# A change to a kernel

A Trainium2 kernel in Tile. Each change is traced through the code before it is run; then its result is given, and at the end why.

## The inputs

From the reference program:

~~~python
kernel_name = 'mk_adaln_ffn_d1_seqx_r4_637a3e'
_drawn_inputs = setup_inputs
def setup_inputs(seed: int=0):
    np.random.seed(seed)
    _w = jnp.asarray
    def _rec_inputs():
        import jax
        import jax.numpy as jnp
        _rk = jax.random.key(seed)
        x = -0.000125 + 0.9999 * jax.random.normal(jax.random.fold_in(_rk, 1), (32, 64, 256), jnp.float32)
        _lenS = 64 - jax.random.randint(jax.random.fold_in(_rk, 7), (32,), 0, max(1, 64 // 4) + 1, jnp.int32)
        _lenS2 = 64 - jax.random.randint(jax.random.fold_in(_rk, 8), (32,), 0, max(1, 64 // 4) + 1, jnp.int32)
        cond_1024 = jax.random.uniform(jax.random.fold_in(_rk, 11), (32, 256), jnp.float32, 0.0, 0.999927)
        return (x, cond_1024)
    x, cond_1024 = _rec_inputs()
    def _L0_cond_setup():
        import jax, jax.numpy as jnp
        import numpy as np
        DT = 0.001
        key = jax.random.key(seed)
        k1, k2 = jax.random.split(key)
        inputs = jax.random.normal(k1, (16, 512, 256), dtype=jnp.float32)
        initial_state = jax.random.uniform(k2, (16, 256), dtype=jnp.float32)
        return {'inputs': inputs, 'initial_state': initial_state}
    _L0_cond_all = _L0_cond_setup()
    _L0_cond_in = {k: v for k, v in _L0_cond_all.items() if k in ()}
    del _L0_cond_all
    def _L0_ffn_setup():
        import jax, jax.numpy as jnp
        import numpy as np
        HID, FFN, E, K = (256, 1024, 8, 2)
        CAP_FACTOR = 1.25
        key = jax.random.key(seed)
        k1, k2, k3, k4 = jax.random.split(key, 4)
        B, T = (4, 512)
        x = jax.random.normal(k1, (B, T, HID), dtype=jnp.float32)
        router_w = jax.random.normal(k2, (E, HID), dtype=jnp.float32) * 0.02
        w1 = jax.random.normal(k3, (E, HID, FFN), dtype=jnp.float32) * 0.02
        w2 = jax.random.normal(k4, (E, FFN, HID), dtype=jnp.float32) * 0.02
        return {'x': x, 'router_w': router_w, 'w1': w1, 'w2': w2}
    _L0_ffn_all = _L0_ffn_setup()
    _L0_ffn_in = {k: v for k, v in _L0_ffn_all.items() if k in ('router_w', 'w1', 'w2')}
    del _L0_ffn_all
    return {'x': x, 'cond_1024': cond_1024, 'L0_ffn_router_w': _L0_ffn_in['router_w'], 'L0_ffn_w1': _L0_ffn_in['w1'], 'L0_ffn_w2': _L0_ffn_in['w2']}
def setup_inputs(seed=0):
    import zlib
    import numpy as np
    out = dict(_drawn_inputs(seed))
    spreads = {}
    factors = {}
    for name, (base, spread) in spreads.items():
        noise = np.random.default_rng([zlib.crc32(name.encode()), seed]).standard_normal(out[name].shape)
        drawn = base * np.exp(spread * noise) if base else spread * noise
        out[name] = jnp.asarray(drawn.astype(out[name].dtype))
    for name, factor in factors.items():
        out[name] = (out[name] * factor).astype(out[name].dtype)
    return out
~~~

## The kernel

This version passes the check below. Parts that the changes do not touch are left out, as marked.

~~~python
from contextlib import ExitStack
import concourse.bass as bass
# ... lines 3 to 10 stand in the diff
ALU = mybir.AluOpType
AX = mybir.AxisListType
PSUM = bass.MemoryType.PSUM
DT = 0.001
# ... lines 15 to 20 stand in the diff
    tc: tile.TileContext,
    x: bass.AP,
    cond: bass.AP,
    router_w: bass.AP,
    w1: bass.AP,
    w2: bass.AP,
    out: bass.AP,
):
    nc = tc.nc
# ... lines 30 to 87 stand in the diff
    iota_t = iota_f("iota_t", [P, NT], [[1, NT]])
# ... lines 89 to 98 stand in the diff
        ps_c = s1.enter_context(tc.tile_pool(name="ps_c", bufs=2, space=PSUM))
        ps_t = s1.enter_context(tc.tile_pool(name="ps_t", bufs=2, space=PSUM))
        ps_1 = s1.enter_context(tc.tile_pool(name="ps_1", bufs=1, space=PSUM))
        initT = big.tile([P, HC, B], F32, name="initT")
# ... lines 103 to 109 stand in the diff
            nc.vector.tensor_copy(rwT[:, c, :], tp[:, :E])
        lg_ps = ps_1.tile([P, NB, E], F32, name="lg_ps")
        for g in range(NG):
            rates = work.tile([P, GB, H], F32, name="rates")
            nc.vector.tensor_scalar(
                rates, x_sb[:, g * GB : (g + 1) * GB, :], 0.0, DT, ALU.max, ALU.mult
            )
            spk = work.tile([P, HC, GB * P], F32, name="spk")
            for c in range(HC):
                cs = ps_c.tile([P, BG, T], F32, name="cs")
                csf = cs.rearrange("p b t -> p (b t)")
                for i in range(GB):
                    nc.tensor.matmul(
                        csf[:, i * P : (i + 1) * P],
                        rates[:, i, c * P : (c + 1) * P],
                        trib,
                        start=True,
                        stop=True,
                    )
                ini = initT[:, c, g * BG : (g + 1) * BG].unsqueeze(2)
                acc = work.tile([P, BG, T + 1], F32, name="acc")
                nc.vector.tensor_copy(acc[:, :, 0:1], ini)
                nc.vector.tensor_tensor(acc[:, :, 1:], cs, ini.to_broadcast([P, BG, T]), ALU.add)
                rnd = work.tile([P, BG, T + 1], I32, name="rnd")
                nc.vector.tensor_copy(rnd, acc)
                above = work.tile([P, BG, T + 1], F32, name="above")
                nc.vector.tensor_tensor(above, rnd, acc, ALU.is_gt)
                fl = acc
                nc.vector.tensor_tensor(fl, rnd, above, ALU.subtract)
                nc.vector.tensor_tensor(
                    spk[:, c, :].rearrange("p (b t) -> p b t", t=T),
                    fl[:, :, 1:],
                    fl[:, :, :T],
                    ALU.subtract,
                )
                nc.scalar.mul(spk[:, c, :], spk[:, c, :], INV_DT)
            spt = work.tile([P, GB, H], F32, name="spt")
            for i in range(GB):
                for c in range(HC):
                    nc.tensor.matmul(
                        lg_ps[:, g * GB + i, :],
                        spk[:, c, i * P : (i + 1) * P],
                        rwT[:, c, :],
                        start=(c == 0),
                        stop=(c == HC - 1),
                    )
                tp = ps_t.tile([P, 512], F32, tag="tp", name=f"tps{g}_{i}")
                for c in range(HC):
                    nc.tensor.transpose(
                        tp[:, c * P : (c + 1) * P], spk[:, c, i * P : (i + 1) * P], ident
                    )
                nc.scalar.copy(spt[:, i, :], tp[:, :H])
            nc.scalar.dma_start(
                spk_dram[g * GB * P : (g + 1) * GB * P, :].rearrange("(i p) h -> p i h", p=P), spt
            )
        def bc(ap, n):
            return ap.unsqueeze(2).to_broadcast([P, ap.shape[1], n])
        pr = big.tile([P, NB, E], F32, name="pr")
        red = big.tile([P, NB], F32, name="red")
        nc.vector.tensor_reduce(red, lg_ps, AX.X, ALU.max)
        nc.vector.tensor_tensor(pr, lg_ps, bc(red, E), ALU.subtract)
        nc.scalar.activation(pr, pr, AF.Exp)
        nc.vector.tensor_reduce(red, pr, AX.X, ALU.add)
        nc.vector.reciprocal(red, red)
        nc.vector.tensor_tensor(pr, pr, bc(red, E), ALU.mult)
        prf = pr.rearrange("p b e -> p (b e)")
        nc.vector.scalar_tensor_tensor(prf, prf, TINY, prf, ALU.is_ge, ALU.mult)
        oh = big.tile([P, K, NB, E], F32, name="oh")
        top = big.tile([P, K, NB], F32, name="top")
        tmp = big.tile([P, NB, E], F32, name="tmp")
        rev_bc = rev_e.unsqueeze(1).to_broadcast([P, NB, E])
        for k in range(K):
            nc.vector.tensor_reduce(top[:, k, :], pr, AX.X, ALU.max)
            nc.vector.tensor_tensor(tmp, pr, bc(top[:, k, :], E), ALU.is_equal)
            nc.vector.tensor_tensor(tmp, tmp, rev_bc, ALU.mult)
            nc.vector.tensor_reduce(red, tmp, AX.X, ALU.max)
            nc.vector.tensor_tensor(oh[:, k], tmp, bc(red, E), ALU.is_equal)
            if k < K - 1:
                ohf = oh[:, k].rearrange("p b e -> p (b e)")
                nc.vector.scalar_tensor_tensor(prf, ohf, -2.0, prf, ALU.mult, ALU.add)
        nc.vector.tensor_tensor(red, top[:, 0, :], top[:, 1, :], ALU.add)
        nc.vector.reciprocal(red, red)
        nc.vector.tensor_tensor(top, top, red.unsqueeze(1).to_broadcast([P, K, NB]), ALU.mult)
        ohf = oh.rearrange("p k b e -> p (k b e)")
        cum_ps = ps_1.tile([P, K * NB * E], F32, name="cum_ps")
        nc.tensor.matmul(cum_ps, tri, ohf, start=True, stop=True)
        tot_ps = ps_1.tile([P, K, NB, E], F32, name="tot_ps")
        nc.tensor.matmul(
            tot_ps.rearrange("p k b e -> p (k b e)"), ones, ohf, start=True, stop=True
        )
        tot = big.tile([P, K, NB, E], F32, name="tot")
        nc.vector.tensor_copy(tot, tot_ps)
        sums = tot
        d = 1
        while d < NB:
            nxt = big.tile([P, K, NB, E], F32, name=f"sums{d}")
            for k in range(K):
                nc.vector.tensor_copy(nxt[:, k, :d], sums[:, k, :d])
                nc.vector.tensor_tensor(nxt[:, k, d:], sums[:, k, d:], sums[:, k, : NB - d], ALU.add)
            sums, d = nxt, 2 * d
        pos = big.tile([P, K, NB, E], F32, name="pos")
        posf = pos.rearrange("p k b e -> p (k b e)")
        nc.vector.tensor_tensor(posf, sums.rearrange("p k b e -> p (k b e)"), tot.rearrange("p k b e -> p (k b e)"), ALU.subtract)
        nc.vector.tensor_tensor(posf, cum_ps, posf, ALU.add)
        nc.vector.tensor_tensor(posf, posf, ohf, ALU.mult)
        place = big.tile([P, K * NB], F32, name="place")
        nc.vector.tensor_reduce(place, pos.rearrange("p k b e -> p (k b) e"), AX.X, ALU.add)
        keep = big.tile([P, K * NB], F32, name="keep")
        nc.vector.tensor_scalar(keep, place, float(CAP), None, ALU.is_le)
        nc.vector.tensor_tensor(
            gate.rearrange("p k b -> p (k b)"), top.rearrange("p k b -> p (k b)"), keep, ALU.mult
        )
        kept = big.tile([P, K, E], F32, name="kept")
        nc.vector.tensor_scalar(kept, sums[:, :, NB - 1, :], float(CAP), None, ALU.min)
        rows = big.tile([P, E], F32, name="rows")
        nc.vector.tensor_tensor(rows, kept[:, 0, :], kept[:, 1, :], ALU.add)
        over = big.tile([P, E, MAXT], F32, name="over")
        nc.vector.tensor_tensor(
            over, bc(rows, MAXT), iota_x.unsqueeze(1).to_broadcast([P, E, MAXT]), ALU.is_gt
        )
        ntile = big.tile([P, E], F32, name="ntile")
        nc.vector.tensor_reduce(ntile, over, AX.X, ALU.add)
# ... lines 232 to 238 left out
        base = big.tile([P, K, E], F32, name="base")
# ... lines 240 to 268 left out
        hit = big.tile([P, K * NB, NT], F32, name="hit")
# ... lines 270 to 273 left out
        for j in range(K * NB):
            i = j % NB
            sel = work.tile([P, P], F32, name="sel")
# ... lines 277 to 283 left out
    with ExitStack() as s2:
        xp = s2.enter_context(tc.tile_pool(name="xp", bufs=4))
        hp = s2.enter_context(tc.tile_pool(name="hp", bufs=2))
# ... lines 287 to 289 left out
        ps_ht = s2.enter_context(tc.tile_pool(name="ps_ht", bufs=2, space=PSUM))
        ps_y = s2.enter_context(tc.tile_pool(name="ps_y", bufs=2, space=PSUM))
        def first(t):
            xg = xp.tile([P, H], F32, name="xg")
            nc.gpsimd.indirect_dma_start(
                out=xg,
                out_offset=None,
                in_=spk_dram[:, :],
                in_offset=bass.IndirectOffsetOnAxis(ap=idx_u[:, t : t + 1], axis=0),
            )
            off = nc.values_load(
                off_i[0:1, t : t + 1],
                engines=[mybir.EngineType.PE],
                min_val=0,
                max_val=(E - 1) * WE,
                skip_runtime_bounds_check_because="the expert's index is clamped to E - 1",
# ... lines 306 to 324 left out
        def second(t, off, h):
            ht = hp.tile([P, FC, P], F32, name="ht")
            for f in range(FF // 512):
                ht_ps = ps_ht.tile([P, 4, P], F32, name="ht_ps")
                for j in range(4):
                    fc = 4 * f + j
                    nc.tensor.transpose(ht_ps[:, j, :], h[:, fc * P : (fc + 1) * P], ident)
                nc.vector.tensor_copy(ht[:, 4 * f : 4 * f + 4, :], ht_ps)
            y_ps = ps_y.tile([P, H], F32, name="y_ps")
            for fc in range(FC):
                nc.tensor.matmul(
                    y_ps,
                    ht[:, fc, :],
                    w2_sb[:, bass.ds(off + fc * H, H)],
                    start=(fc == 0),
                    stop=(fc == FC - 1),
                )
            y = yp.tile([P, H], F32, name="y")
            nc.scalar.copy(y, y_ps)
            nc.sync.dma_start(y_dram[t * P : (t + 1) * P, :], y)
# ... lines 345 to 351 left out
    with tc.tile_pool(name="op", bufs=4) as op:
        for i in range(NB):
            acc = x_sb[:, i, :]
            for k in range(K):
                yk = op.tile([P, H], F32, tag=f"yk{k}", name=f"yk{k}_{i}")
                nc.gpsimd.indirect_dma_start(
                    out=yk,
                    out_offset=None,
                    in_=y_dram[:, :],
                    in_offset=bass.IndirectOffsetOnAxis(ap=slot_u[:, k, i : i + 1], axis=0),
# ... lines 362 to 382 left out
    for i, (shape, dtype) in enumerate(_OUTS):
# ... lines 384 to 390 left out
~~~

## The check

Each version is built for the chip and then run in the instruction-level simulator with its race detector on. The run must end, and the outputs must be finite and agree with the reference within bounds. A version can fail by a data race, a semaphore race, a deadlock, NaN or inf, wrong values, a read of memory that it has not written, or a refusal by the build. The simulator fills memory that was never written with NaN and refuses most reads of bytes that still belong to an earlier tile. Tile gives a tile its slot at its first write; tiles of one tag take their slots in the order in which the code first writes them, while other ready work may be reordered; a deadlock over slots is found when the kernel is built. The race detector takes semaphore waits and drains, with what follows from them, as order. Queue order serves between TensorE's matmuls and transposes, except in the row-tile case below; on another engine it does not order a compute instruction's write after an earlier compute instruction's read, whatever the distance. It also counts as data races, when nothing orders them, two engines on one PSUM bank and 32-partition quadrant, reads included; two matmuls from different row tiles of one tiling mode into one bank and quadrant; and two Pool instructions in which different Q7 cores both read or both write the same 16 partitions, the cores being counted from each operand's start partition. A wait on an engine's compute instruction covers its earlier compute instructions. Most reads of SBUF or PSUM bytes last written under another tensor's name are refused, padding included.

## Change 1, to the kernel above

~~~diff
--- before.py
+++ after.py
@@ -3,8 +3,10 @@
 import concourse.tile as tile
 from concourse import mybir
 from concourse._compat import with_exitstack
+from concourse.ap import dram_disjoint_views
 from concourse.masks import make_identity, make_upper_triangular
 F32 = mybir.dt.float32
+BF16 = mybir.dt.bfloat16
 I32 = mybir.dt.int32
 U32 = mybir.dt.uint32
 AF = mybir.ActivationFunctionType
@@ -15,6 +17,8 @@
 INV_DT = 999.99995
 TINY = 2.0**-126
 CAP_FACTOR = 1.25
+def tiles_at_most(N, E, K):
+    return (K * N + E * 127) // 128
 @with_exitstack
 def adaln_ffn_kernel(
     ctx: ExitStack,
@@ -30,58 +34,727 @@
     P = 128
     B, T, H = x.shape
     E, _, FF = w1.shape
+    N = B * T
+    NB = N // P
+    HC = H // P
+    FC = FF // P
+    WE = HC * FF
+    assert WE == FC * H
+    of = out.rearrange("b t h -> (b t) h")
+    const = ctx.enter_context(tc.tile_pool(name="const", bufs=1))
+    wpool = ctx.enter_context(tc.tile_pool(name="weights", bufs=1))
+    dram = ctx.enter_context(tc.tile_pool(name="dram", bufs=1, space=bass.MemoryType.DRAM))
+    cond_sb = const.tile([B, H], F32, name="cond_sb")
+    nc.scalar.dma_start(cond_sb, cond)
+    x_sb = const.tile([P, NB, H], F32, name="x_sb")
+    xf = x.rearrange("b t h -> (b t) h").rearrange("(i p) h -> p i h", p=P)
+    for s in (slice(0, 2), slice(2, 4), slice(4, 6), slice(6, 8), slice(8, 12), slice(12, 16)):
+        nc.sync.dma_start(x_sb[:, s, :], xf[:, s, :])
+    rw_sb = const.tile([E, H], F32, name="rw_sb")
+    nc.scalar.dma_start(rw_sb, router_w)
+    w2_sb = wpool.tile([P, E * WE], F32, name="w2_sb")
+    for e in range(E):
+        nc.sync.dma_start(
+            w2_sb[:, e * WE : (e + 1) * WE].rearrange("p (c h) -> p c h", c=FC),
+            w2[e].rearrange("(c p) h -> p c h", p=P),
+        )
+    for s in (slice(0, 8), slice(8, 16)):
+        nc.sync.dma_start(of.rearrange("(i p) h -> p i h", p=P)[:, s, :], x_sb[:, s, :])
+    spk_dram = dram.tile([N, H], F32, name="spk_dram")
+    y_dram = dram.tile([tiles_at_most(N, E, 2) * P, H], F32, name="y_dram")
+    shape = (B, T, H, E, FF)
+    bad_i = const.tile([P, 1], I32, name="bad_i")
+    sparse(tc, x.rearrange("b t h -> (b t) h"), x_sb, cond_sb, rw_sb, w1.rearrange("e h f -> (e h) f"), w2_sb, out, bad_i, shape)
+    bad = nc.values_load(
+        bad_i[0:1, 0:1],
+        min_val=0,
+        max_val=16 * P,
+        skip_runtime_bounds_check_because="it is a count of flags, at most 16 in a partition",
+    )
+    with tc.If(bad > 0):
+        general(tc, x_sb, cond_sb, rw_sb, w1, w2_sb, out, spk_dram, y_dram, shape)
+SB = 32
+RE = 32
+@with_exitstack
+def sparse(ctx, tc, xf, x_sb, cond_sb, rw_sb, w1r, w2_sb, out, bad_i, shape):
+    nc = tc.nc
+    P = 128
+    B, T, H, E, FF = shape
     K = 2
     N = B * T
     NB = N // P
     HC = H // P
     FC = FF // P
     WE = HC * FF
-    assert WE == FC * H
     CAP = max(1, int(CAP_FACTOR * N / E * K))
-    NT = (K * N + E * (P - 1)) // P
+    JT = NB * SB // P
+    BT = NB // JT
+    W = 2
+    JW = JT // W
+    BW = NB // W
+    D = P // RE
+    Q = E // D
+    FAR = 4096.0
+    assert E * H <= FAR
+    FEW = 2.0**100
+    sc = ctx.enter_context(tc.tile_pool(name="sc", bufs=1))
+    warm = sc.tile([P, 4], F32, name="warm")
+    nc.vector.memset(warm, 0.0)
+    nc.scalar.activation(warm, warm, AF.Sqrt)
+    zero = sc.tile([P, 1], F32, name="zero")
+    nc.vector.memset(zero, 0.0)
+    busy = sc.tile([P, 512], BF16, name="busy")
+    nc.vector.memset(busy, 0.0)
+    selc = sc.tile([3 * B, B], BF16, name="selc")
+    selt = sc.tile([3 * B, B, T], BF16, name="selt")
+    nc.gpsimd.memset(selc, 0.0)
+    def diagonal(ap, base, value):
+        nc.gpsimd.affine_select(
+            out=ap,
+            in_=ap,
+            compare_op=ALU.not_equal,
+            fill=value,
+            base=base,
+            pattern=[[-1, ap.shape[1]]],
+            channel_multiplier=1,
+        )
+    def iota(out, pattern, base=0, channel_multiplier=0):
+        nc.gpsimd.iota(
+            out,
+            pattern=pattern,
+            base=base,
+            channel_multiplier=channel_multiplier,
+            allow_small_or_imprecise_dtypes=True,
+        )
+    for c in range(3):
+        diagonal(selc[c * B : (c + 1) * B, :], 0, 1.0)
+    trib = sc.tile([P, P], F32, name="trib")
+    make_upper_triangular(nc, trib)
+    for j in range(P // T - 1):
+        nc.gpsimd.memset(trib[j * T : (j + 1) * T, (j + 1) * T :], 0.0)
+    for q in range(4):
+        s = slice(q * B // 4, (q + 1) * B // 4)
+        spread = nc.vector.tensor_copy(selt[:, s, :], selc[:, s].unsqueeze(2).to_broadcast([3 * B, B // 4, T]))
+    ident = sc.tile([P, P], F32, name="ident")
+    make_identity(nc, ident)
+    cols = sc.tile([P, HC, 4], BF16, name="cols")
+    hid = sc.tile([P, HC], I32, name="hid")
+    nc.gpsimd.iota(hid, pattern=[[P, HC]], base=0, channel_multiplier=1)
+    nc.gpsimd.memset(cols[:, :, 0], -FEW)
+    nc.gpsimd.tensor_copy(cols[:, :, 1], hid)
+    hsq = sc.tile([P, HC], I32, name="hsq")
+    nc.gpsimd.tensor_tensor(hsq, hid, hid, ALU.mult)
+    blk = sc.tile([P, JT], F32, name="blk")
+    blk_i = sc.tile([P, JT], I32, name="blk_i")
+    nc.gpsimd.iota(blk_i, pattern=[[0, JT]], base=0, channel_multiplier=1)
+    blk_j = sc.tile([P, JT], F32, name="blk_j")
+    iota(blk_j, [[BT, JT]])
+    dm = sc.tile([P, P], BF16, name="dm")
+    dmt = sc.tile([P, P], BF16, name="dmt")
+    nc.gpsimd.memset(dm, 0.0)
+    nc.gpsimd.memset(dmt, 0.0)
+    for j in range(P // T):
+        s = slice(j * T, (j + 1) * T)
+        diagonal(dm[s, s], 0, 1.0)
+        diagonal(dm[s, s], 1, -1.0)
+        diagonal(dmt[s, s], 0, 1.0)
+        diagonal(dmt[s, s], -1, -1.0)
+    tri = sc.tile([P, P], BF16, name="tri")
+    make_upper_triangular(nc, tri)
+    iota_s = sc.tile([P, SB, BT], BF16, name="iota_s")
+    iota(iota_s, [[1, SB], [0, BT]], base=1)
+    turn_r = sc.tile([P, SB, BT], F32, name="turn_r")
+    iota(turn_r, [[1, SB], [SB, BT]])
+    place = sc.tile([P, 1], BF16, name="place")
+    iota(place, [[1, 1]], channel_multiplier=1)
+    ones = sc.tile([P, P], BF16, name="ones")
+    nc.gpsimd.memset(ones, 1.0)
+    iota_r = sc.tile([P, RE, JW], BF16, name="iota_r")
+    iota(iota_r, [[1, RE], [0, JW]], base=1)
+    w1_row = sc.tile([P, Q, 2], F32, name="w1_row")
+    for d in range(D):
+        iota(w1_row[d * RE : (d + 1) * RE], [[D * H, Q], [int(FAR), 2]], base=d * H)
+    info = sc.tile([P, JT, 4], BF16, name="info")
+    nc.gpsimd.memset(info[:, :, 2], 1.0)
+    iota_p = sc.tile([P, P], BF16, name="iota_p")
+    iota(iota_p, [[1, P]], base=1)
+    iota_o = sc.tile([P, P], F32, name="iota_o")
+    iota(iota_o, [[1, P]], base=1)
+    own = sc.tile([P, D], F32, name="own")
+    nc.gpsimd.memset(own, 0.0)
+    for d in range(D):
+        nc.gpsimd.memset(own[d * RE : (d + 1) * RE, d : d + 1], 1.0)
+    what = sc.tile([P, JT, 3], BF16, name="what")
+    nc.gpsimd.memset(what[:, :, 2], 1.0)
+    xlim = sc.tile([P, 1], F32, name="xlim")
+    nc.gpsimd.memset(xlim, -0.9 / (T * DT))
+    flag = sc.tile([P, 10], BF16, name="flag")
+    nc.gpsimd.memset(flag, 0.0)
+    srank = sc.tile([P, 1], I32, name="srank")
+    turn = sc.tile([P, 1], F32, name="turn")
+    trs = sc.tile([P, P], BF16, name="trs")
+    tok1 = sc.tile([P, JT], F32, name="tok1")
+    def rest_of_constants():
+        nc.vector.tensor_scalar(hid, hsq, 8, 9, ALU.logical_shift_right, ALU.logical_shift_left)
+        nc.vector.tensor_copy(cols[:, :, 2], hid)
+        nc.vector.tensor_scalar(hid, hsq, 255, 1, ALU.bitwise_and, ALU.logical_shift_left)
+        nc.vector.tensor_copy(cols[:, :, 3], hid)
+        nc.vector.tensor_scalar(srank, blk_i[:, 0:1], BT.bit_length() - 1, None, ALU.logical_shift_right)
+        nc.vector.tensor_scalar(blk_i, blk_i, BT - 1, None, ALU.bitwise_and)
+        nc.vector.tensor_tensor(blk, blk_i, blk_j, ALU.add)
+        nc.vector.tensor_copy(turn, srank)
+        nc.vector.scalar_tensor_tensor(turn, blk[:, 0:1], float(SB), turn, ALU.mult, ALU.add)
+        nc.vector.tensor_scalar(trs, turn_r.rearrange("p s q -> p (s q)"), turn, None, ALU.is_ge)
+        nc.vector.tensor_scalar(tok1, blk, float(P), 1.0, ALU.mult, ALU.add)
+    gp = ctx.enter_context(tc.tile_pool(name="gp", bufs=1))
+    w1g = gp.tile([P, W, Q, 2, FF], F32, name="w1g")
+    def clear(w, q):
+        return nc.scalar.copy(w1g[:, w, q, 1, :], zero[:, 0:1].to_broadcast([P, FF]))
+    def pieces(out3, of, tmp):
+        nc.vector.tensor_copy(out3[0], of)
+        nc.vector.tensor_tensor(tmp, of, out3[0], ALU.subtract)
+        nc.vector.tensor_copy(out3[1], tmp)
+        nc.vector.tensor_tensor(tmp, tmp, out3[1], ALU.subtract)
+        return nc.vector.tensor_copy(out3[2], tmp)
+    def bc(ap, n):
+        return ap.unsqueeze(2).to_broadcast([P, ap.shape[1], n])
+    big = ctx.enter_context(tc.tile_pool(name="big", bufs=1))
+    work = ctx.enter_context(tc.tile_pool(name="work", bufs=6))
+    fw = ctx.enter_context(tc.tile_pool(name="fw", bufs=2))
+    psum = ctx.enter_context(tc.tile_pool(name="psum", bufs=1, space=PSUM))
+    wide = [psum.tile([P, 512], F32, name=f"wide{i}") for i in range(4)]
+    mid = [psum.tile([P, 512], F32, name=f"mid{i}") for i in range(2)]
+    small = [psum.tile([P, 512], F32, name=f"small{w}") for w in range(W)]
+    used = [0] * W
+    def few(w, cols):
+        used[w] += cols
+        return small[w][:, used[w] - cols : used[w]]
+    told_last = [None] * W
+    def tell(w, out_, lhsT, rhs, start, stop):
+        with ExitStack() as after:
+            if told_last[w] is not None:
+                after.enter_context(tc.issue_after(told_last[w].ins))
+            told_last[w] = nc.tensor.matmul(out_, lhsT, rhs, start=start, stop=stop)
+        return told_last[w]
+    spun = [0]
+    def spin(n):
+        for _ in range(n):
+            spun[0] += 1
+            last = nc.tensor.matmul(mid[spun[0] % 2], busy[:, :P], busy, start=True, stop=True)
+        return last
+    spin(8)
+    con = big.tile([3 * B, H], BF16, name="con")
+    ctmp = big.tile([B, H], F32, name="ctmp")
+    with tc.issue_after(spread.ins):
+        pieces([con[c * B : (c + 1) * B, :] for c in range(3)], cond_sb, ctmp)
+    ge = big.tile([P, NB, H], BF16, name="ge")
+    sums = big.tile([P, NB], BF16, name="sums")
+    nb = P // T
+    def states(gs):
+        for g in gs:
+            rel = work.tile([P, 2, H], F32, name="rel")
+            made = nc.scalar.activation(rel, x_sb[:, 2 * g : 2 * g + 2, :], AF.Relu, scale=DT)
+            for r in range(2):
+                i = 2 * g + r
+                cs = wide[i % 4][:, :H]
+                nc.tensor.matmul(cs, trib, rel[:, r, :], start=True, stop=False)
+                summed = nc.tensor.matmul(
+                    cs,
+                    selt[:, i * nb : (i + 1) * nb, :].rearrange("p b t -> p (b t)"),
+                    con,
+                    start=False,
+                    stop=True,
+                )
+                counted = nc.vector.tensor_scalar(
+                    ge[:, i, :], cs, 1.0, None, ALU.is_ge, ALU.add, accum_out=sums[:, i : i + 1]
+                )
+        return made, summed, counted
+    C = 3 * E + 4
+    rwt = big.tile([P, HC, E], F32, name="rwt")
+    rtmp = big.tile([P, HC, E], F32, name="rtmp")
+    rwc = big.tile([P, HC, C], BF16, name="rwc")
+    def router():
+        tp = few(0, HC * E).rearrange("p (c e) -> p c e", e=E)
+        for c in range(HC):
+            nc.tensor.transpose(tp[:, c, :], rw_sb[:, c * P : (c + 1) * P], ident[:E, :E])
+        nc.scalar.mul(rwt, tp, INV_DT)
+        pieces([rwc[:, :, c * E : (c + 1) * E] for c in range(3)], rwt, rtmp)
+        nc.vector.tensor_copy(rwc[:, :, 3 * E :], cols)
+    rk = big.tile([P, NB], BF16, name="rk")
+    sel = big.tile([P, JT, SB, BT], BF16, name="sel")
+    lg = big.tile([P, JT, E], F32, name="lg")
+    best = big.tile([P, JT, 8], F32, name="best")
+    oh = big.tile([P, JT, E], BF16, name="oh")
+    valid = big.tile([P, JT], BF16, name="valid")
+    lg_w, tok_w = [None] * W, [None] * W
+    NH = 3
+    rows = [big.tile([P, E, JW], BF16, name=f"rows{n}") for n in range(NH)]
+    hit = [big.tile([P, Q, D, RE, JW], BF16, name=f"hit{n}") for n in range(NH)]
+    more = big.tile([P, JW, E], BF16, name="more")
+    over = big.tile([P, JW], BF16, name="over")
+    idx = [[big.tile([P, Q], U32, name=f"idx{w}{k}") for k in range(2)] for w in range(W)]
+    def slots_to_rows(n, q, j):
+        return hit[n][:, q, :, :, j].rearrange("p d r -> p (d r)")
+    def tiles(n):
+        return range(JW) if n < 2 else range(JW, JT)
+    members = ((0,), (1, 2))
+    def strike(n, q):
+        nc.vector.tensor_tensor(
+            hit[n][:, q],
+            rows[n][:, q * D : (q + 1) * D, :].unsqueeze(2).to_broadcast([P, D, RE, JW]),
+            iota_r.unsqueeze(1).to_broadcast([P, D, RE, JW]),
+            ALU.is_equal,
+        )
+    def chain(w):
+        bs, js = slice(w * BW, (w + 1) * BW), slice(w * JW, (w + 1) * JW)
+        df = few(w, BW)
+        tell(w, df, dm, sums[:, bs], True, True)
+        live = big.tile([P, BW], BF16, name=f"live{w}")
+        nc.vector.tensor_scalar(live, df, 0.0, None, ALU.not_equal)
+        rank = few(w, BW)
+        tell(w, rank, tri, live, True, True)
+        nc.vector.tensor_tensor(rk[:, bs], rank, live, ALU.mult)
+        nc.vector.tensor_tensor(
+            sel[:, js],
+            rk[:, bs].rearrange("p (j q) -> p j q", q=BT).unsqueeze(2).to_broadcast([P, JW, SB, BT]),
+            iota_s.unsqueeze(1).to_broadcast([P, JW, SB, BT]),
+            ALU.is_equal,
+        )
+        seld = big.tile([P, JW, SB, BT], BF16, name=f"seld{w}")
+        sd = mid[0][:, : JW * P].rearrange("p (j s) -> p j s", j=JW)
+        nc.tensor.matmul(
+            sd.rearrange("p j s -> p (j s)"),
+            dmt,
+            sel[:, js].rearrange("p j s q -> p (j s q)"),
+            start=True,
+            stop=True,
+        )
+        for j in range(JW):
+            copy = nc.vector.tensor_copy if j == 0 else nc.scalar.copy
+            copy(seld[:, j].rearrange("p s q -> p (s q)"), sd[:, j])
+        spt = big.tile([P, JW, HC, P], BF16, name=f"spt{w}")
+        for j in range(JW):
+            at = mid[1][:, : HC * P] if j == 0 else mid[0][:, HC * P :]
+            sp = at.rearrange("p (c s q) -> p c s q", c=HC, q=BT)
+            for c in range(HC):
+                for q in range(BT):
+                    nc.tensor.matmul(
+                        sp[:, c, :, q],
+                        ge[:, (w * JW + j) * BT + q, c * P : (c + 1) * P],
+                        seld[:, j, :, q],
+                        start=True,
+                        stop=True,
+                    )
+            copy = nc.vector.tensor_copy if j == 0 else nc.scalar.copy
+            copy(spt[:, j].rearrange("p c s -> p (c s)"), at)
+        ps = few(w, JW * C).rearrange("p (j c) -> p j c", c=C)
+        lg_w[w] = ps
+        for j in range(JW):
+            for c in range(HC):
+                tell(w, ps[:, j], spt[:, j, c, :], rwc[:, c], c == 0, False)
+                tell(
+                    w,
+                    ps[:, j, 3 * E + 2 : 3 * E + 3],
+                    spt[:, j, c, :],
+                    rwc[:, c, C - 1 :],
+                    False,
+                    c == HC - 1,
+                )
+        nc.vector.tensor_reduce(
+            lg[:, js], ps[:, :, : 3 * E].rearrange("p j (c e) -> p j e c", c=3), AX.X, ALU.add
+        )
+        for j in range(w * JW, (w + 1) * JW):
+            nc.vector.max(out=best[:, j, :], in_=lg[:, j, :])
+        least = big.tile([P, JW], F32, name=f"least{w}")
+        nc.vector.scalar_tensor_tensor(
+            least, ps[:, :, 3 * E], FEW / 2, best[:, js, K - 1], ALU.add, ALU.max
+        )
+        nc.vector.tensor_tensor(oh[:, js], lg[:, js], bc(least, E), ALU.is_ge)
+        sq = big.tile([P, JW], F32, name=f"sq{w}")
+        root = big.tile([P, JW], F32, name=f"root{w}")
+        s1 = ps[:, :, 3 * E + 1]
+        nc.scalar.activation(sq, s1, AF.Square)
+        nc.vector.tensor_tensor(root, ps[:, :, 3 * E + 2], sq, ALU.subtract)
+        nc.scalar.activation(root, root, AF.Relu)
+        rooted = nc.scalar.activation(root, root, AF.Sqrt)
+        cum = few(w, (w + 1) * JW * E).rearrange("p (j e) -> p j e", e=E)
+        if w == 0:
+            own_oh = [oh[:, j, :] for j in range(JW)]
+        else:
+            own_oh = [more[:, j, :] for j in range(JW)] + [oh[:, j, :] for j in range(JW, JT)]
+        for g in range(w + 1):
+            gs = slice(g * JW, (g + 1) * JW)
+            src = more if (w, g) == (1, 0) else oh[:, gs]
+            tell(
+                w,
+                cum[:, gs].rearrange("p j e -> p (j e)"),
+                trs,
+                src.rearrange("p j e -> p (j e)"),
+                True,
+                False,
+            )
+            for j in range((g + 1) * JW - 1):
+                lo = max(j + 1, g * JW)
+                tell(
+                    w,
+                    cum[:, lo : (g + 1) * JW, :],
+                    ones,
+                    own_oh[j].unsqueeze(1).to_broadcast([P, (g + 1) * JW - lo, E]),
+                    False,
+                    j == (g + 1) * JW - 2,
+                )
+            n = g if w == 0 else g + 1
+            nc.vector.tensor_tensor(
+                rows[n].rearrange("p e j -> p j e"), cum[:, gs], src, ALU.mult
+            )
+        nc.vector.tensor_scalar(info[:, js, 3], ps[:, :, 3 * E], -1.5 * FEW, None, ALU.is_le)
+        nc.vector.tensor_tensor(root, s1, root, ALU.add)
+        nc.vector.tensor_scalar(info[:, js, 0], root, 2.0 * (H - 1), None, ALU.min)
+        nc.vector.scalar_tensor_tensor(info[:, js, 1], s1, 2.0, info[:, js, 0], ALU.mult, ALU.subtract)
+        ri = few(w, Q * 4).rearrange("p (q c) -> p q c", c=4)
+        far = big.tile([P, Q], F32, name=f"far{w}")
+        for q in range(Q):
+            want = [(n, j) for n in members[w] for j in range(JW)]
+            for n in members[w]:
+                strike(n, q)
+            for n, j in want:
+                told = tell(
+                    w,
+                    ri[:, q, :],
+                    slots_to_rows(n, q, j),
+                    info[:, tiles(n)[j], :],
+                    (n, j) == want[0],
+                    (n, j) == want[-1],
+                )
+            s = slice(q, q + 1)
+            nc.vector.scalar_tensor_tensor(idx[w][0][:, s], ri[:, s, 0], 0.5, w1_row[:, s, 0], ALU.mult, ALU.add)
+            nc.vector.scalar_tensor_tensor(far[:, s], ri[:, s, 1], 0.5, w1_row[:, s, 1], ALU.mult, ALU.add)
+            placed = nc.vector.scalar_tensor_tensor(idx[w][1][:, s], ri[:, s, 3], -FAR, far[:, s], ALU.mult, ALU.add)
+            for k in range(2):
+                nc.gpsimd.indirect_dma_start(
+                    out=w1g[:, w, q, k, :],
+                    out_offset=None,
+                    in_=w1r,
+                    in_offset=bass.IndirectOffsetOnAxis(ap=idx[w][k][:, s], axis=0),
+                    bounds_check=E * H - 1,
+                    oob_is_err=False,
+                )
+        tok_w[w] = few(w, JW)
+        for j in range(JW):
+            tell(
+                w, tok_w[w][:, j : j + 1], sel[:, w * JW + j].rearrange("p s q -> p (s q)"), place, True, True
+            )
+        nc.vector.tensor_scalar(valid[:, js], ps[:, :, 3 * E], -0.5 * FEW, None, ALU.is_le)
+        return rooted, told, placed
+    def left_over():
+        most = big.tile([P, JW], F32, name="most")
+        nc.vector.tensor_reduce(most, rows[0].rearrange("p e j -> p j e"), AX.X, ALU.max)
+        nc.vector.tensor_scalar(over, most, float(RE), None, ALU.is_gt)
+        nc.vector.tensor_tensor(more, oh[:, :JW], bc(over, E), ALU.mult)
+    states(range(2))
+    rest_of_constants()
+    router()
+    made, _, _ = states(range(2, NB // 4))
+    with tc.issue_after(made.ins):
+        clear(0, 0)
+        clear(0, 1)
+    chain(0)
+    states(range(NB // 4, NB // 2))
+    left_over()
+    clear(1, 0)
+    clear(1, 1)
+    rooted, told, placed = chain(1)
+    with tc.issue_after(told.ins):
+        spin(10)
+    late = ExitStack()
+    late.enter_context(tc.issue_after(placed.ins))
+    g0 = big.tile([P, JT], F32, name="g0")
+    g1 = big.tile([P, JT], F32, name="g1")
+    gap = big.tile([P, JT], F32, name="gap")
+    nc.vector.tensor_tensor(gap, best[:, :, 1], best[:, :, 0], ALU.subtract)
+    with tc.issue_after(rooted.ins):
+        risen = nc.scalar.activation(g1, gap, AF.Exp)
+    with tc.issue_after(risen.ins):
+        nc.scalar.activation(warm, g1, AF.Gelu)
+    nc.vector.tensor_scalar(g0, g1, 1.0, None, ALU.add)
+    nc.vector.reciprocal(g0, g0)
+    nc.vector.tensor_tensor(g1, g1, g0, ALU.mult)
+    ohk = big.tile([P, K, JT, E], BF16, name="ohk")
+    nc.vector.tensor_tensor(ohk[:, 0], lg, bc(best[:, :, 0], E), ALU.is_equal)
+    nc.vector.tensor_tensor(ohk[:, 0], ohk[:, 0], oh, ALU.mult)
+    nc.vector.tensor_tensor(ohk[:, 1], oh, ohk[:, 0], ALU.subtract)
+    cc = big.tile([P, K, JT], BF16, name="cc")
+    for k in range(K):
+        nc.vector.tensor_tensor(cc[:, k, :], ohk[:, k, :, k], valid, ALU.subtract)
+    cp = few(0, K * JT).rearrange("p (k j) -> p k j", k=K)
+    tell(0, cp.rearrange("p k j -> p (k j)"), trs, cc.rearrange("p k j -> p (k j)"), True, False)
+    for j in range(JT - 1):
+        tell(0, cp[:, :, j + 1 :], ones, bc(cc[:, :, j], JT - 1 - j), False, j == JT - 2)
+    for w in range(W):
+        js = slice(w * JW, (w + 1) * JW)
+        nc.vector.tensor_copy(what[:, js, 0], tok_w[w])
+    nc.gpsimd.tensor_copy(what[:, :, 1], blk)
+    nc.vector.tensor_tensor(tok1, tok1, what[:, :, 0], ALU.add)
+    pos = big.tile([P, K, JT], F32, name="pos")
+    nc.vector.tensor_tensor(pos, cp, tok1.unsqueeze(1).to_broadcast([P, K, JT]), ALU.add)
+    g = big.tile([P, K, JT, E], F32, name="g")
+    for k, gk in enumerate((g0, g1)):
+        nc.vector.tensor_tensor(g[:, k], ohk[:, k], bc(gk, E), ALU.mult)
+        nc.vector.scalar_tensor_tensor(
+            g[:, k, :, k], pos[:, k, :], float(CAP), g[:, k, :, k], ALU.is_le, ALU.mult
+        )
+    gsum = big.tile([P, JT, E], F32, name="gsum")
+    nc.vector.tensor_tensor(gsum, g[:, 0], g[:, 1], ALU.add)
+    gpc = big.tile([P, JT, E, 3], BF16, name="gpc")
+    gated = pieces([gpc[:, :, :, c] for c in range(3)], gsum, g[:, 0])
+    member = [big.tile([P, JW], BF16, name="member0"), big.tile([P, JT], BF16, name="member1")]
+    spot = [big.tile([P, JW], BF16, name="spot0"), big.tile([P, JT], BF16, name="spot1")]
+    nc.vector.tensor_tensor(member[0], valid[:, :JW], over, ALU.subtract)
+    nc.vector.tensor_copy(member[1][:, :JW], over)
+    nc.vector.tensor_copy(member[1][:, JW:], valid[:, JW:])
+    for w in range(W):
+        n = (w + 1) * JW
+        at = few(w, n)
+        tell(w, at, tri, member[w], True, False)
+        for j in range(n - 1):
+            tell(
+                w, at[:, j + 1 :], ones, member[w][:, j : j + 1].to_broadcast([P, n - 1 - j]), False, j == n - 2
+            )
+        nc.vector.tensor_tensor(spot[w], at, member[w], ALU.mult)
+    late.close()
+    gate = big.tile([P, W, Q], F32, name="gate")
+    back = big.tile([P, W, Q, P], F32, name="back")
+    def returns(w):
+        gr = few(w, Q * D * 3).rearrange("p (q d c) -> p q d c", d=D, c=3)
+        ro = few(w, Q)
+        want = [(n, j) for n in members[w] for j in range(JW)]
+        for q in range(Q):
+            for n, j in want:
+                tell(
+                    w,
+                    gr[:, q].rearrange("p d c -> p (d c)"),
+                    slots_to_rows(n, q, j),
+                    gpc[:, tiles(n)[j], q * D : (q + 1) * D, :].rearrange("p d c -> p (d c)"),
+                    (n, j) == want[0],
+                    (n, j) == want[-1],
+                )
+            for n, j in want:
+                t = tiles(n)[j]
+                tell(
+                    w,
+                    ro[:, q : q + 1],
+                    slots_to_rows(n, q, j),
+                    spot[w][:, t : t + 1],
+                    (n, j) == want[0],
+                    (n, j) == want[-1],
+                )
+        gd = big.tile([P, Q, D], F32, name=f"gd{w}")
+        nc.vector.tensor_reduce(gd, gr, AX.X, ALU.add)
+        nc.vector.tensor_tensor(gd, gd, own.unsqueeze(1).to_broadcast([P, Q, D]), ALU.mult)
+        nc.vector.tensor_reduce(gate[:, w, :], gd, AX.X, ALU.add)
+        ros = big.tile([P, Q], F32, name=f"ros{w}")
+        nc.vector.tensor_copy(ros, ro)
+        for q in range(Q):
+            made = nc.vector.tensor_scalar(
+                back[:, w, q, :], iota_o, ros[:, q : q + 1], gate[:, w, q : q + 1], ALU.is_equal, ALU.mult
+            )
+        return made
+    xg = big.tile([P, W, H], F32, name="xg")
+    idx_x = big.tile([P, W], U32, name="idx_x")
+    idx_s = big.tile([P, W], U32, name="idx_s")
+    def tokens(w):
+        n = (w + 1) * JW
+        onto = big.tile([P, n, P], BF16, name=f"onto{w}")
+        nc.vector.tensor_tensor(onto, bc(spot[w], P), iota_p.unsqueeze(1).to_broadcast([P, n, P]), ALU.is_equal)
+        to_ps = few(w, 3)
+        for j in range(n):
+            tell(w, to_ps, onto[:, j, :], what[:, j, :], j == 0, j == n - 1)
+        to = big.tile([P, 3], F32, name=f"to{w}")
+        nc.vector.tensor_copy(to, to_ps)
+        tk = big.tile([P, 1], F32, name=f"tk{w}")
+        nc.vector.scalar_tensor_tensor(tk, to[:, 1:2], float(P), to[:, 0:1], ALU.mult, ALU.add)
+        nc.vector.tensor_copy(idx_x[:, w : w + 1], tk)
+        none = big.tile([P, 1], F32, name=f"none{w}")
+        nc.vector.tensor_scalar(none, to[:, 2:3], -2.0 * N, 2.0 * N, ALU.mult, ALU.add)
+        nc.vector.tensor_tensor(idx_s[:, w : w + 1], tk, none, ALU.add)
+        nc.gpsimd.indirect_dma_start(
+            out=xg[:, w, :],
+            out_offset=None,
+            in_=xf,
+            in_offset=bass.IndirectOffsetOnAxis(ap=idx_x[:, w : w + 1], axis=0),
+            bounds_check=N - 1,
+            oob_is_err=False,
+        )
+    worst = big.tile([P, 10], F32, name="worst")
+    xhigh = big.tile([P, W * Q], F32, name="xhigh")
+    def check(n, op, value, col, parts=P):
+        nc.vector.tensor_scalar(
+            flag[:parts, n : n + 1], worst[:parts, col : col + 1], value, None, op
+        )
+    def checks():
+        nc.vector.tensor_reduce(worst[:B, 0:1], cond_sb, AX.X, ALU.max)
+        nc.vector.tensor_reduce(worst[:B, 1:2], cond_sb, AX.X, ALU.min)
+        check(0, ALU.is_ge, 1.0, 0, B)
+        check(1, ALU.is_lt, 0.0, 1, B)
+        nc.vector.tensor_reduce(worst[:, 3:4], rk, AX.X, ALU.max)
+        check(3, ALU.is_gt, float(SB), 3)
+        for w in range(W):
+            nc.vector.tensor_reduce(worst[:, 8:9] if w else worst[:, 9:10], spot[w], AX.X, ALU.max)
+        nc.vector.tensor_tensor(worst[:, 8:9], worst[:, 8:9], worst[:, 9:10], ALU.max)
+        check(8, ALU.is_gt, float(P), 8)
+        many = big.tile([P, 4], F32, name="many")
+        for w in range(W):
+            nc.vector.tensor_reduce(many[:, w : w + 1], lg_w[w][:, :, 3 * E], AX.X, ALU.min)
+        for n in (1, 2):
+            nc.vector.tensor_reduce(many[:, 1 + n : 2 + n], rows[n], AX.XY, ALU.max)
+        nc.vector.tensor_reduce(worst[:, 4:5], many[:, 0:2], AX.X, ALU.min)
+        check(4, ALU.is_lt, -2.5 * FEW, 4)
+        nc.vector.tensor_reduce(worst[:, 5:6], many[:, 2:4], AX.X, ALU.max)
+        check(5, ALU.is_gt, float(RE), 5)
+        red = big.tile([P, JT], F32, name="red")
+        nc.vector.tensor_reduce(red, oh, AX.X, ALU.add)
+        nc.vector.scalar_tensor_tensor(red, valid, -float(K), red, ALU.mult, ALU.add)
+        nc.vector.tensor_tensor(red, red, red, ALU.mult)
+        nc.vector.tensor_reduce(worst[:, 6:7], red, AX.X, ALU.max)
+        check(6, ALU.is_gt, 0.5, 6)
+        nc.vector.tensor_reduce(worst[:, 7:8], gap, AX.X, ALU.min)
+        check(7, ALU.is_lt, -60.0, 7)
+    def hidden(w, q):
+        h = fw.tile([P, FF], F32, name="h")
+        g = w1g[:, w, q]
+        for f in range(FF // 512):
+            s = slice(f * 512, (f + 1) * 512)
+            summed = nc.vector.tensor_tensor(g[:, 0, s], g[:, 0, s], g[:, 1, s], ALU.add)
+            nc.scalar.activation(h[:, s], g[:, 0, s], AF.Gelu, scale=INV_DT)
+        return h, summed
+    turns = [0]
+    def turn_rows(h):
+        u = turns[0]
+        turns[0] += 1
+        ht = fw.tile([P, FC, P], F32, name="ht")
+        for f in range(FF // 512):
+            ht_ps = wide[f].rearrange("p (c s) -> p c s", s=P)
+            for c in range(4):
+                across = nc.tensor.transpose(ht_ps[:, c, :], h[:, (4 * f + c) * P : (4 * f + c + 1) * P], ident)
+            if f == 0:
+                copied = nc.vector.tensor_copy(ht[:, 4 * f : 4 * f + 4, :], ht_ps)
+            else:
+                turned = nc.scalar.copy(ht[:, 4 * f : 4 * f + 4, :], ht_ps)
+        n = NB // (W * Q)
+        junk = fw.tile([P, n * H], BF16, name="junk")
+        with tc.issue_after(turned.ins):
+            nc.scalar.activation(
+                junk,
+                x_sb[:, u * n : (u + 1) * n, :].rearrange("p i h -> p (i h)"),
+                AF.Relu,
+                bias=xlim,
+                accum_out=xhigh[:, u : u + 1],
+            )
+        return ht, copied, across
+    def second(q, ht, y_ps, cs):
+        for c in cs:
+            for d in range(D):
+                at = (q * D + d) * WE + c * H
+                nc.tensor.matmul(
+                    y_ps[d * RE : (d + 1) * RE, :],
+                    ht[:, c, d * RE : (d + 1) * RE],
+                    w2_sb[:, at : at + H],
+                    start=(c == 0),
+                    stop=(c == FC - 1),
+                )
+    def taken(y_ps):
+        y = fw.tile([P, H], F32, name="y")
+        nc.vector.tensor_copy(y, y_ps)
+        return y
+    views = [v.rearrange("b t h -> (b t) h") for v in dram_disjoint_views(out, W)]
+    def give(w, q, y):
+        total = mid[w][:, :H]
+        nc.tensor.matmul(total, back[:, w, q, :], y, start=(q == 0), stop=(q == Q - 1))
+        if q == Q - 1:
+            o = fw.tile([P, H], F32, name="o")
+            nc.vector.tensor_tensor(o, total, xg[:, w, :], ALU.add)
+            nc.gpsimd.indirect_dma_start(
+                out=views[w],
+                out_offset=bass.IndirectOffsetOnAxis(ap=idx_s[:, w : w + 1], axis=0),
+                in_=o,
+                in_offset=None,
+                bounds_check=N - 1,
+                oob_is_err=False,
+            )
+    order = [(w, q) for w in range(W) for q in range(Q)]
+    h, _ = hidden(*order[0])
+    ht, copied, across = turn_rows(h)
+    with tc.issue_after(copied.ins):
+        h, _ = hidden(*order[1])
+    with tc.issue_after(across.ins):
+        for w in range(W):
+            returns(w)
+    done = None
+    for u, (w, q) in enumerate(order):
+        y_ps = wide[2 + u % 2][:, :H]
+        second(q, ht, y_ps, range(FC // 2))
+        if done is not None:
+            give(*done)
+        ht_u = ht
+        if u + 1 < len(order):
+            ht, _, _ = turn_rows(h)
+        if u + 2 < len(order):
+            h, _ = hidden(*order[u + 2])
+        second(q, ht_u, y_ps, range(FC // 2, FC))
+        done = w, q, taken(y_ps)
+        if u == 0:
+            tokens(0)
+        if u == 1:
+            tokens(1)
+            with tc.issue_after(copied.ins):
+                checks()
+    give(*done)
+    nc.vector.tensor_reduce(worst[:, 2:3], xhigh, AX.X, ALU.max)
+    check(2, ALU.is_gt, 0.0, 2)
+    bad_ps = few(0, 10)
+    tell(0, bad_ps, ones, flag, True, True)
+    nbad = big.tile([P, 1], F32, name="nbad")
+    nc.vector.tensor_reduce(nbad, bad_ps, AX.X, ALU.add)
+    nc.vector.tensor_copy(bad_i, nbad)
+@with_exitstack
+def general(ctx, tc, x_sb, cond_sb, rw_sb, w1, w2_sb, out, spk_dram, y_dram, shape):
+    nc = tc.nc
+    P = 128
+    B, T, H, E, FF = shape
+    K = 2
+    N = B * T
+    NB = N // P
+    HC = H // P
+    FC = FF // P
+    WE = HC * FF
+    CAP = max(1, int(CAP_FACTOR * N / E * K))
+    NT = tiles_at_most(N, E, K)
     MAXT = -(-min(K * CAP, N) // P)
     GB = 4
     NG = NB // GB
     BG = GB * P // T
-    xf = x.rearrange("b t h -> (b t) h").rearrange("(i p) h -> p i h", p=P)
     of = out.rearrange("b t h -> (b t) h").rearrange("(i p) h -> p i h", p=P)
-    const = ctx.enter_context(tc.tile_pool(name="const", bufs=1))
-    wpool = ctx.enter_context(tc.tile_pool(name="weights", bufs=1))
-    dram = ctx.enter_context(tc.tile_pool(name="dram", bufs=1, space=bass.MemoryType.DRAM))
-    x_sb = const.tile([P, NB, H], F32, name="x_sb")
-    for g in range(NG):
-        nc.sync.dma_start(x_sb[:, g * GB : (g + 1) * GB, :], xf[:, g * GB : (g + 1) * GB, :])
-    cond_sb = const.tile([B, H], F32, name="cond_sb")
-    nc.scalar.dma_start(cond_sb, cond)
-    rw_sb = const.tile([E, H], F32, name="rw_sb")
-    nc.scalar.dma_start(rw_sb, router_w)
-    w1_sb = wpool.tile([P, E * WE], F32, name="w1_sb")
-    w2_sb = wpool.tile([P, E * WE], F32, name="w2_sb")
+    gc = ctx.enter_context(tc.tile_pool(name="gc", bufs=1))
+    w1_sb = gc.tile([P, E * WE], F32, name="w1_sb")
     for e in range(E):
         nc.sync.dma_start(
             w1_sb[:, e * WE : (e + 1) * WE].rearrange("p (c f) -> p c f", c=HC),
             w1[e].rearrange("(c p) f -> p c f", p=P),
         )
-        nc.sync.dma_start(
-            w2_sb[:, e * WE : (e + 1) * WE].rearrange("p (c h) -> p c h", c=FC),
-            w2[e].rearrange("(c p) h -> p c h", p=P),
-        )
-    spk_dram = dram.tile([N, H], F32, name="spk_dram")
-    y_dram = dram.tile([NT * P, H], F32, name="y_dram")
-    ident = const.tile([P, P], F32, name="ident")
+    ident = gc.tile([P, P], F32, name="ident")
     make_identity(nc, ident)
-    tri = const.tile([P, P], F32, name="tri")
+    tri = gc.tile([P, P], F32, name="tri")
     make_upper_triangular(nc, tri)
-    trib = const.tile([P, P], F32, name="trib")
+    trib = gc.tile([P, P], F32, name="trib")
     make_upper_triangular(nc, trib)
     for j in range(P // T - 1):
         nc.gpsimd.memset(trib[j * T : (j + 1) * T, (j + 1) * T :], 0.0)
-    ones = const.tile([P, P], F32, name="ones")
+    ones = gc.tile([P, P], F32, name="ones")
     nc.gpsimd.memset(ones, 1.0)
     def iota_f(name, shape, pattern, base=0, channel_multiplier=0):
-        t_i = const.tile(shape, I32, name=name + "_i")
+        t_i = gc.tile(shape, I32, name=name + "_i")
         nc.gpsimd.iota(t_i, pattern=pattern, base=base, channel_multiplier=channel_multiplier)
-        t_f = const.tile(shape, F32, name=name)
+        t_f = gc.tile(shape, F32, name=name)
         nc.vector.tensor_copy(t_f, t_i)
         return t_f
     iota_p = iota_f("iota_p", [P, P], [[1, P]])
@@ -89,10 +762,10 @@
     iota_x = iota_f("iota_x", [P, MAXT], [[P, MAXT]])
     tok_id = iota_f("tok_id", [P, NB], [[P, NB]], channel_multiplier=1)
     rev_e = iota_f("rev_e", [P, E], [[-1, E]], base=E)
-    slot_u = const.tile([P, K, NB], U32, name="slot_u")
-    gate = const.tile([P, K, NB], F32, name="gate")
-    idx_u = const.tile([P, NT], U32, name="idx_u")
-    off_i = const.tile([P, NT], I32, name="off_i")
+    slot_u = gc.tile([P, K, NB], U32, name="slot_u")
+    gate = gc.tile([P, K, NB], F32, name="gate")
+    idx_u = gc.tile([P, NT], U32, name="idx_u")
+    off_i = gc.tile([P, NT], I32, name="off_i")
     with ExitStack() as s1:
         big = s1.enter_context(tc.tile_pool(name="big", bufs=1))
         work = s1.enter_context(tc.tile_pool(name="work", bufs=2))
@@ -103,7 +776,7 @@
         rwT = big.tile([P, HC, E], F32, name="rwT")
         for c in range(HC):
             tp = ps_t.tile([P, 512], F32, tag="tp", name=f"tpi{c}")
-            nc.tensor.transpose(tp[:, :B], cond_sb[:, c * P : (c + 1) * P], ident[:B, :B])
+            nc.tensor.transpose(tp[:, :B], cond_sb[:B, c * P : (c + 1) * P], ident[:B, :B])
             nc.vector.tensor_copy(initT[:, c, :], tp[:, :B])
             tp = ps_t.tile([P, 512], F32, tag="tp", name=f"tpr{c}")
             nc.tensor.transpose(tp[:, :E], rw_sb[:, c * P : (c + 1) * P], ident[:E, :E])
~~~

### Trace

1. Hunks in order.
- Imports: `dram_disjoint_views`, `BF16`; new helper `tiles_at_most`.
- Main body: loads `cond_sb`, `x_sb`, `rw_sb`, `w2_sb`; copies `x_sb` to `out`; calls `sparse`; loads `bad_i` into a register; runs `general` under `tc.If(bad > 0)`.
- `sparse`: pools `sc`, `gp`, `big`, `work` (6), `fw` (2), `psum` with `wide0..3`, `mid0..1`, `small0..1`; indirect gathers and a scatter.
- `general`: the old body, constants and `w1_sb` moved to pool `gc`.
- Last hunks: `const` becomes `gc`; `cond_sb[:B, ...]`, the same slice.

2. Numbers. N=2048, NB=16, HC=2, FC=8, WE=2048, CAP=640, JT=4, BT=4, JW=2, BW=8, D=4, Q=2, nb=2, C=28.

3. PSUM space. Four, two and two tiles of 512 fp32 make 8 banks, the whole of PSUM. `sparse` has its own exit stack, so the banks are free before `general` opens its pools. `few(0, ...)` takes 16+8+8+56+16+8+2+8+2+24+2+3+10 = 163 columns; `few(1, ...)` takes 8+8+56+32+8+2+4+24+2+3 = 147. Both fit in 512.

4. SBUF space per partition. `w2_sb` 64 KiB, `x_sb` 16, `w1g` 2·2·2·1024·4 = 32, `ge` 8, `work` 12, `fw` 2·(4+4+2+1+1) = 24, `selt` 4, three `hit` 3, the rest near 21. About 184 KiB against about 208. `general` holds what the old kernel held.

5. Is every `ge` and `sums` column written before `chain` reads it? `states(range(2))` and `range(2, 4)` give i = 0..7; `chain(0)` reads `sums[:, 0:8]` and `ge[:, (0+j)*4+q]`, 0..7. `range(4, 8)` gives 8..15 ahead of `chain(1)`. Covered. Each `cs` group is `trib` with start, then `selt` without, in bank `wide[i % 4]`, one group at a time.

6. Can a start on `small[w]` clear an open group's bits? The Trainium skill, page PSUM — Partial Sum Buffer, states that a starting matmul clears the bits of the whole bank on its quadrants. `tell` chains each matmul behind `told_last[w]` with `issue_after`, so groups run in code order. In `ps`, j=0 runs c=0 start, then three accumulations, and finishes before j=1 starts. `cum`: the start writes columns of `gs`, and accumulations go to `lo:(g+1)*JW`, inside them (w=1, g=1: j=0,1 give lo=2; j=2 gives lo=3). The `router` transposes write `small[0]` outside `tell`, but `ps` needs `rwc`, which follows them, and the earlier `df` and `rank` are single matmuls. Closed.

7. `spin` into `mid`. `spin(8)` is traced before `sd`, `spin(10)` after `chain(1)` and before `give`. These are same-tile write-after-write and write-after-read edges, which Tile tracks. `give` opens `mid[w]` at q=0 and closes it at q=1; between them only `wide` and `small` are written. No start lands in the open bank.

8. `sd` and `at`. `sd` is `mid[0][:, :256]`; j=1 uses `mid[0][:, 256:]`, j=0 `mid[1][:, :256]`. Eight strided matmuls, `sp[:, c, :, q]`, each starting, fill all 256 columns; a start clears bits, not data. VectorE reads `sd[:, 0]` and ScalarE `sd[:, 1]` in one bank of one tile, a pair that Tile serialises.

9. `second`. Outputs start at partitions 0, 32, 64, 96 with K=128: column tiles, not row tiles, and each group owns a quadrant. `y_ps` is `wide[2 + u % 2]`, while `turn_rows` uses `wide[0]`, `wide[1]`, so the group split at `FC // 2` stays intact.

10. Slots in `fw`. `ht`: the next tile is written while `ht_u` is live, two live of two. `h`: h1 is consumed by `turn_rows` at u=0 before h2 is written. `y`: y_u is written at the end of trip u and read by `give` in trip u+1. No cycle.

11. Gathers into `w1g`. k=0: index `ri0*0.5 + (q*D+d)*H`, with `info0 <= 510`; the largest is 7·256+255 = 2047, within `E*H-1`. An empty slot has `ri` = 0 and fetches a valid row, so all 128 partitions are written. k=1: `w1_row[..., 1]` adds FAR=4096, removed only when `ri3` = 1; skipped rows keep the zeros from `clear(w, q)`, traced before `chain(w)`. For one spike at h: `ps[26]` = 2h², `sq` = h², root = h, `info0` = 2h, `info1` = 0. For spikes a, b: root = |a−b|, giving 2·max and 2·min. The bf16 values are even and at most 510, so exact; `cols` 2 and 3 split 2h² into 8-bit parts. The Sqrt table is approximate, but an error far below 1 rounds away in bf16, and a near-zero `info1` occurs only when the index is out of bounds anyway.

12. Unwritten reads. `info` columns 0, 1, 3 are written per `js`; `chain(1)` member 1 reads tiles 0, 1, written in `chain(0)`. `what` columns come from `tok_w`, `blk`, memset. `flag` is memset; `worst[:B, 0:2]` is read on B partitions only. `xhigh` gets u = 0..3 from four `turn_rows` calls. `idx_x` for an empty row is 0, so `xg` is full; `idx_s` becomes 4096 and is skipped. `over` precedes `member`. All are written first.

13. Writes to `out`. The bulk copy uses `of`; the scatters use `views[w]` from `dram_disjoint_views(out, W)`. The two scatters touch disjoint tokens, since `member[0] = valid - over` and `member[1]` holds `over` plus the second wave. Whether a view write is ordered after the bulk copy rests on the helper, whose code is not printed; the Trainium skill does not say. Without that edge this is a DRAM race.

14. Partition operands. `pieces` writes `con[32:64]` and `con[64:96]` from partitions 0..31, and the second subtraction reads `ctmp` (start 0) with `con[32:64]` (start 32). The Trainium skill, page VectorE: DVE Perf Modes, states that the compiler back end compares the start partitions of the SBUF inputs of `tensor_tensor` and refuses with NCC_IBIR297 when they differ. The line is `nc.vector.tensor_tensor(tmp, tmp, out3[1], ALU.subtract)` with `tmp = ctmp`, shape [32, 256] at partition 0, and `out3[1] = con[B : 2*B, :]` at partition 32. Both are in SBUF (`big`). The first subtraction has `cond_sb` and `con[0:32]`, both at 0, and is legal; the second is not. The other calls of `pieces` slice the free dimension only. Tile adds waits against the hang of such a pair, which shows the tracer accepts it, but that does not alter the operand starts the back end compares. Since the version is built for the chip, this line meets the rule.

15. Remaining places. `accum_out=sums` is bf16, and `tensor_reduce` outputs are fp32; counts up to 256 are exact, though a low-precision check of the builder on `sums` would also be a refusal. Pool instructions on `selc[32:64]`, `own` and `w1_row` slices follow writes by differently counted cores; their order rests on Tile's waits.

16. Weighing. The refusal of step 14 does not depend on schedule and comes at build, ahead of any run; its doubt is whether this build applies that back-end check. The possible race of step 13 ranks second, wrong values from the sparse logic third. The forecast is a refusal by the build.

Verdict before the run: the build refuses it (chance of passing: 36 in 100).

### Result

The version passed the check.

## Why change 1 passed

A near version read memory that it had not written, or went out of bounds:

~~~text
RuntimeError: Attempt to read data for sbuf tensor cols_125 (id: 18) accessed memory that's partially uninitialized
~~~

From that version to this one (the hunks that bear on the fault; 11 others are left out):

~~~diff
--- before.py
+++ after.py
@@ -446,6 +453,6 @@
         nc.vector.tensor_tensor(more, oh[:, :JW], bc(over, E), ALU.mult)
     states(range(2))
+    rest_of_constants()
     router()
-    rest_of_constants()
     made, _, _ = states(range(2, NB // 4))
     with tc.issue_after(made.ins):
~~~

The tile `cols`, shape `[P, HC, 4]`, is filled in two places. At setup, `nc.gpsimd.memset(cols[:, :, 0], -FEW)` and `nc.gpsimd.tensor_copy(cols[:, :, 1], hid)` write columns 0 and 1. Columns 2 and 3 are written only inside `rest_of_constants`, by `nc.vector.tensor_copy(cols[:, :, 2], hid)` and `nc.vector.tensor_copy(cols[:, :, 3], hid)`. Its one reader is the last line of `router`, `nc.vector.tensor_copy(rwc[:, :, 3 * E :], cols)`, which takes all four columns.

The order of two calls keeps this right: `rest_of_constants()` stands before `router()`, so both writes are traced ahead of the read and Tile makes the read depend on them. The near version called `router()` first, and the copy met two written and two unwritten columns. That matches "cols_125 ... partially uninitialized". The message names the tensor only; the code shows no other reader. The rule, that in most reads every byte must first be written under that name, comes from the check and the message.

The check did not raise a refusal that a skill page describes. The Trainium skill, page VectorE: DVE Perf Modes, states that the compiler back end refuses a `tensor_tensor` whose SBUF inputs start on different partitions. `ctmp` at 0 with `con[32:64]` is such a pair, and the version that passed was built with it. On the chip: not run.

The trace in hindsight. Step 14 went wrong: "Since the version is built for the chip, this line meets the rule." The partitions, 0 and 32, were counted correctly, but it was assumed that this build applies that comparison to this instruction. No printed line shows that it does. The step itself noted that Tile adds waits for such a pair, and step 16 named the doubt, yet still ranked the refusal above a pass.

No step visited the writers of `cols`. Step 12 says "All are written first" without listing it, though the calls `rest_of_constants()` then `router()` close it in one line.

Step 11's "a near-zero `info1` occurs only when the index is out of bounds anyway" is false: two spikes with the lower at 0 give `info1` = 0 in bounds, exact once `info0` has rounded.

Step 13's race on `out` was not reported. The sums 163 and 147 recount correctly.

To carry over. Where a constant tile is filled partly at setup and partly in a helper called later, list the writer of each column and check that the helper's call stands before the first reader's. A `tensor_tensor` with SBUF inputs on different start partitions was built in this check despite the skill page, so it is a doubt for the chip, not a certain refusal here.
